# A change to a kernel

A Trainium2 kernel in raw Bass. Each change is traced through the code before it is run; then its result is given, and at the end why.

## The inputs

From the reference program:

~~~python
kernel_name = 'mk_seq_postln_d2_jaxref_r8_f1b02a'
~~~

The reference program's inputs, by name, type and shape:

~~~text
L0_attn_x: float32 [4, 1024, 128]
L0_attn_mask: int32 [4, 256]
L0_attn_Wq: float32 [128, 128]
L0_attn_bq: float32 [128]
L0_attn_Wk: float32 [128, 128]
L0_attn_bk: float32 [128]
L0_attn_Wv: float32 [128, 128]
L0_attn_bv: float32 [128]
L0_attn_Wo: float32 [128, 128]
L0_attn_bo: float32 [128]
L0_ffn_Wq: float32 [128, 2560]
L0_ffn_Wkv: float32 [128, 5120]
L0_ffn_Ws: float32 [128, 40]
L0_ffn_Wd: float32 [128, 40]
L0_ffn_Wo: float32 [64, 640]
L1_attn_Wq: float32 [128, 128]
L1_attn_bq: float32 [128]
L1_attn_Wk: float32 [128, 128]
L1_attn_bk: float32 [128]
L1_attn_Wv: float32 [128, 128]
L1_attn_bv: float32 [128]
L1_attn_Wo: float32 [128, 128]
L1_attn_bo: float32 [128]
L1_ffn_w_r: float32 [128, 1]
L1_ffn_b_r: float32 [1]
L1_ffn_W1: float32 [128, 512]
L1_ffn_b1: float32 [512]
L1_ffn_W2: float32 [512, 128]
L1_ffn_b2: float32 [128]
~~~

## The kernel

This version passes the check below. Parts that the changes do not touch are left out, as marked.

~~~python
import concourse.bass as bass
from concourse import mybir
from contextlib import ExitStack, nullcontext
F32 = mybir.dt.float32
F32R = mybir.dt.float32r
BF16 = mybir.dt.bfloat16
I32 = mybir.dt.int32
ALU = mybir.AluOpType
ACT = mybir.ActivationFunctionType
AX = mybir.AxisListType
P = 128
B, T, D = 4, 1024, 128
NT = T // P
HALF = 512
LN_EPS = 1e-5
H = 16
HD = D // H
ONE = 1
class Steps:
    def __init__(self, eng, sem, base=0):
        self.eng, self.sem, self.base, self.n = eng, sem, base, 0
# ... lines 22 to 25 left out
    def settle(self):
        self.eng.wait_ge(self.sem, self.base + self.n)
# ... lines 28 to 34 left out
def layer_norm_parts(nc, st, y, out, stats, mv, rs, tmp):
    for half in range(2):
        for t in range(4 * half, 4 * half + 4):
            st.done(nc.vector.bn_stats(stats[:, t, :], y[:, t, :]))
        yield
# ... lines 40 to 43 left out
    yield
# ... lines 45 to 49 left out
    for _ in range(3):
# ... lines 51 to 53 left out
        yield
    for half in range(2):
# ... lines 56 to 58 left out
        yield
def layer_norm(nc, st, y, out, stats, mv, rs, tmp):
    st.settle()
    for _ in layer_norm_parts(nc, st, y, out, stats, mv, rs, tmp):
        pass
LN_PARTS = 8
LN_STEPS = 3 * NT + 3 + 9
class Signals:
# ... lines 67 to 69 left out
        def sem(name):
            self.handles.append(self.held.enter_context(self.nc.semaphore(tag + name)))
            return self.handles[-1]
        return sem
    def clear(self, eng):
        numbers = sorted(handle.num for handle in self.handles)
        first = 0
        for n in range(1, len(numbers) + 1):
            if n == len(numbers) or numbers[n] != numbers[n - 1] + 1:
                eng.sem_clear(range(numbers[first], numbers[n - 1] + 1))
                first = n
    def release(self):
        self.held.close()
class Programs:
    def sync(self, body):
        self.sync_body = body
    def gpsimd(self, body):
        self.gpsimd_body = body
    def scalar(self, body):
        self.scalar_body = body
    def tensor(self, body):
        self.tensor_body = body
    def vector(self, body):
        self.vector_body = body
# ... lines 94 to 103 stand in the diff
    pe.wait_ge(judged, 3)
    nc.tensor.matmul(row, good[:, 0:1], ident[:, :], start=True, stop=True).then_inc(judged, 1)
def raise_flag(nc, dve, judged, row, total, count, flag):
    dve.wait_ge(judged, 4)
    nc.vector.reduce_sum(total[0:1, 0:1], row, AX.X).then_inc(judged, 1)
    dve.wait_ge(judged, 5)
    nc.vector.tensor_scalar(flag, total[0:1, 0:1], float(count), None, ALU.is_lt).then_inc(judged, 1)
    dve.wait_ge(judged, 6)
class ExpertFront:
# ... lines 113 to 117 left out
    def __init__(self, nc, ctx, signals, I, tag):
        NH, E, NG = self.NH, self.E, self.NG
        self.nc, self.I, self.tag = nc, I, tag
        held = lambda name, shape: ctx.enter_context(nc.sbuf_tensor(tag + name, shape, F32))
        self.picked, self.xT = held("picked", [P, 2, NT, NH * E]), held("xT", [P, T])
        self.base = self.end = nc.sbuf_base
        sb, sem = self.place, signals.names(tag)
# ... lines 125 to 133 left out
        self.clear, self.x_high, self.x_low, self.steps = map(sem, ("clear", "x_high", "x_low", "steps"))
    def place(self, name, shape, dt=F32):
        tensor = self.nc.alloc_sbuf_tensor_at(self.tag + name, shape, dt, offset=self.end)
# ... lines 137 to 139 left out
        self.end += -(-size // 32) * 32
# ... lines 141 to 155 left out
    def zero_beats(self):
        self.nc.gpsimd.memset(self.beats[:, :, :, :], 0.0).then_inc(self.clear, 1)
# ... lines 158 to 207 left out
def linear_into(nc, x_dram, out, ps, ident, I, place, signals, front):
    ctx = ExitStack()
    with ctx:
        sb = lambda name, shape, dt=F32: ctx.enter_context(nc.sbuf_tensor("a_" + name, shape, dt))
        sem = signals.names("a_")
# ... lines 213 to 268 left out
        def _(sp):
            def load_x(b):
                sp.dma_start(xs[:, b * NT:(b + 1) * NT, :], x_dram[b].rearrange("(t p) c -> p t c", p=P)).then_inc(x_in[b], 16)
            load_x(0)
            sp.dma_start(ident[:, :], I["ident"]).then_inc(ident_in, 16)
            for dst, src in ((wq, "L0_attn_Wq"), (wk, "L0_attn_Wk")):
                sp.dma_start(dst[:, :], I[src]).then_inc(qk_in, 16)
            for dst, src in ((bq, "L0_attn_bq"), (bk, "L0_attn_bk")):
                sp.dma_start(dst[:, :], I[src].rearrange("(p o) -> p o", o=1)).then_inc(qk_in, 16)
            sp.dma_start(wv[:, :, :], I["L0_attn_Wv"]).then_inc(v_in, 16)
            sp.dma_start(bv[:, :], I["L0_attn_bv"]).then_inc(v_in, 16)
            for dst, src in ((heads, "heads"), (spread, "spread")):
                sp.dma_start(dst[:, :], I[src]).then_inc(sel_in, 16)
            sp.dma_start(sel[:, :, :], I["sel"]).then_inc(sel_in, 16)
            sp.dma_start(wo[:, :], I["L0_attn_Wo"]).then_inc(o_in, 16)
            sp.dma_start(bo_all[:, :], I["L0_attn_bo"].rearrange("(o n) -> o n", o=1).broadcast_to([P, D])).then_inc(o_in, 16)
            for b in range(1, B):
                load_x(b)
            front.load_gates(sp)
            for n in range(2):
                front.load_weights(sp, n, n)
# ... lines 290 to 332 left out
        def _(act):
            nc.scalar.preload_act_table(ACT.Exp)
            def piece(n, kind, b, half):
# ... lines 336 to 357 left out
                elif kind == "turn_share":
                    nc.scalar.copy(share_rows[:, cols], bank[0:H, :]).then_inc(used_act, 1)
# ... lines 360 to 382 left out
        def _(pe):
            def piece(n, kind, b, half):
# ... lines 385 to 463 left out
        def _(dve):
# ... lines 465 to 491 left out
            def shares(b):
# ... lines 493 to 496 left out
                nc.vector.tensor_scalar(den[:, :], bank_of(n)[:, 0:NT * H], 1e-6, None, ALU.add).then_inc(used_dve, 1)
# ... lines 498 to 537 left out
            for b in range(B):
                for j in range(NJ):
# ... lines 540 to 546 left out
                    if j == 3 and b:
                        for half in range(2):
                            add_residual(b - 1, half)
                        norm = moment_parts(b - 1)
# ... lines 551 to 555 left out
                    if j == 5 and b == B - 1:
                        front.split_low(dve, 0)
                        dve.wait_ge(*reads(index["gates", b, 1]))
                        dve.wait_ge(front.clear, 1)
# ... lines 560 to 577 left out
def switch_attention(nc, x, out, ps, ident, I, place, signals, past, front, lead, recips, with_max, tag):
# ... lines 579 to 586 left out
    with ctx:
        sb = lambda name, shape, dt=F32: ctx.enter_context(nc.sbuf_tensor(tag + name, shape, dt))
        sem = signals.names(tag)
# ... lines 590 to 618 left out
        w_in, w_low, clear, x_low, steps = front.w_in, front.w_low, front.clear, front.x_low, front.steps
# ... lines 620 to 631 left out
        turn_b, acc_b = ps[:, 2, :], ps[:, 3, :]
# ... lines 633 to 680 left out
        def _(sp):
            if not ready:
                front.load_gates(sp)
                for n in range(2):
                    front.load_weights(sp, n, n)
            for e in range(E):
                at = DH * (e % 2)
                sp.dma_start(wo[at:at + DH, e // 2, :], I["L0_ffn_Wo"][:, e * D:(e + 1) * D]).then_inc(wo_in, 16)
            front.load_weights(sp, 2, 2)
            def batch(b, first, last):
                for h in range(NH):
                    if not (last and h + 3 >= NH):
                        front.load_weights(sp, b * NH + h + 3, (h + 3) % NH)
            batches(sp, batch)
            if lead is not None:
                sp.wait_ge(proj_ps, U * B * NH)
                sp.wait_ge(tok_rdy, TOK0 + NT * B * NH)
                lead.load(sp)
                lead.lay_first(sp)
        @block.gpsimd
        def _(pool):
# ... lines 702 to 706 left out
            nc.gpsimd.memset(ones[:, :], 1.0).then_inc(clear, 1)
# ... lines 708 to 760 left out
        def _(act):
# ... lines 762 to 794 left out
            def copy_acc(n):
                act.wait_ge(pv_done, PV0 + NT * (n + 1))
                act.wait_ge(accT_ps, ACCT0 + n)
                nc.scalar.copy(acc[:, :], acc_b).then_inc(acc_sb, 1)
# ... lines 799 to 889 left out
        def _(pe):
# ... lines 891 to 932 left out
            def turn(n, j):
                for p in range(NT // 2):
                    last = nc.tensor.transpose(turn_b[:, p * P:(p + 1) * P], tok[:, n % 4, j, 2 * p:2 * p + 2, :].rearrange("p a d -> p (a d)"), ident[:, :])
                last.then_inc(turn_ps, 1)
# ... lines 937 to 1080 left out
            pe.wait_ge(clear, 2)
# ... lines 1082 to 1118 left out
        def _(dve):
# ... lines 1120 to 1139 left out
            def reciprocals(n):
                dve.wait_ge(sumT_ps, SUMT0 + n + 1)
                nc.vector.reciprocal(recips[:, bass.ds(n * NT, NT)].rearrange("p (j m) -> p j m", j=4), turn_b[:, 0:2 * P].rearrange("p (m j c) -> p j m c", m=2, j=4)[:, :, :, 0]).then_inc(recip_rdy, 1)
# ... lines 1143 to 1153 left out
            def normalize(n):
# ... lines 1155 to 1157 left out
                nc.vector.tensor_tensor(o[:, :, :].rearrange("p (j f) d -> p f j d", f=2), turn_b.rearrange("p (j f d) -> p f j d", j=4, f=2),
                                        recips[:, bass.ds(n * NT, NT)].rearrange("p (f j) -> p f j", f=2).unsqueeze(3).broadcast_to([P, 2, 4, DH]), ALU.mult).then_inc(o_rdy, 1)
# ... lines 1160 to 1204 left out
            def period(n, b, h, par, before, ahead, start, has_next, projecting, splitting, slots, norm_last, gates_next):
                if gates_next and h == 1:
                    waiting["gates"] = gate_parts(b + 1)
                if norm_last and h == 4:
                    waiting["norm"] = moment_parts(b - 1)
                for p in range(NT // 2):
# ... lines 1211 to 1229 left out
                    if gates_next and (2 <= h <= 5 or h == 1 and p == 3):
                        next(waiting["gates"], None)
                        if h < 5:
                            next(waiting["gates"], None)
                    if norm_last and h in (4, 5) and p % 2:
                        next(waiting["norm"])
# ... lines 1236 to 1241 left out
            dve.wait_ge(clear, 2)
# ... lines 1243 to 1262 left out
def rotary_attention(nc, x, out, ps, ident, I, place, signals, tag):
# ... lines 1264 to 1267 left out
    NP = H // 2
    Z_PIECES = [(kind, half) for half in range(2) for kind in ("turn_out", "project_out")]
    X_PIECES = ([("turn_x", 0), ("turn_x", 1)] + [(kind, half) for kinds in (("q", "q_sw"), ("k", "k_sw")) for half in range(2) for kind in kinds]
                + [("v", 0), ("v", 1)])
    NZ, NX = len(Z_PIECES), len(X_PIECES)
# ... lines 1273 to 1276 left out
    with ctx:
        sb = lambda name, shape, dt=F32: ctx.enter_context(nc.sbuf_tensor(tag + name, shape, dt))
        sem = signals.names(tag)
# ... lines 1280 to 1297 left out
        recips, ok, good, total = sb("recips", [P, B * H * NT]), sb("ok", [P, B * H * NT]), sb("good", [P, 1]), sb("total", [1, 1])
        judged = sem("judged")
# ... lines 1300 to 1302 left out
        w_in, swapped, clear, bias_ps, bias_sb = map(sem, ("w_in", "swapped", "clear", "bias_ps", "bias_sb"))
        x_in, filled, used, rope_steps = map(sem, ("x_in", "filled", "used", "rope_steps"))
# ... lines 1305 to 1308 left out
        acc_b = [ps[:, 4, :], ps[:, 5, :]]
# ... lines 1310 to 1316 left out
        def z_index(b, k):
            return NX + (NZ + NX) * b + k
# ... lines 1319 to 1337 left out
        def _(sp):
# ... lines 1339 to 1358 left out
            sp.wait_ge(clear, 4)
# ... lines 1360 to 1375 left out
        def _(pool):
            pool.sem_inc(vg_rdy, ONE)
            nc.gpsimd.memset(ones[:, :], 1.0).then_inc(clear, 1)
# ... lines 1379 to 1383 left out
            nc.gpsimd.memset(vg[:, :, :, :, :], 0.0).then_inc(clear, 1)
            nc.gpsimd.memset(qpad[:, :, :, :].bitcast(F32), 0.0).then_inc(clear, 1)
            pool.wait_ge(clear, 3)
            nc.gpsimd.memset(vg[:, :, :, :, HD:HD + 1], 1.0).then_inc(clear, 1)
            pool.wait_ge(bias_sb, 3)
            pool.wait_ge(clear, 4)
            def residual(b):
                pool.wait_ge(used, z_index(b, NZ))
                nc.gpsimd.tensor_tensor(xb[:, :, :], x[:, bass.ds(b * NT, NT), :], b_all[:, 1, :].unsqueeze(1).broadcast_to([P, NT, D]), ALU.add).then_inc(xb_rdy, 1)
            def batch(b, first, last):
                pool.wait_ge(used, z_index(b, 0))
# ... lines 1395 to 1403 left out
        def _(act):
            act.sem_inc(exp_rdy, ONE)
            nc.scalar.preload_act_table(ACT.Exp)
            with act.Fori(0, B * NP) as pair:
                for kt in range(NT):
                    step = pair * NT + kt
                    act.wait_ge(pv_done, ONE + VC - 1 + step)
                    for s in range(2):
                        act.wait_ge(score_ps, ONE + SC + 2 * step + s + 1)
                        nc.scalar.activation(probs[:, kt % 2, s, :], score_b[s], ACT.Exp, scale=float(HD) ** -0.5).then_inc(exp_rdy, 1)
        @block.tensor
        def _(pe):
# ... lines 1416 to 1418 left out
            pe.wait_ge(clear, 1)
# ... lines 1420 to 1423 left out
            for j in range(2):
                nc.tensor.matmul(ps[:, 1 + j, 0:D], ones[0:1, 0:P], rows[:, 2 + j, :], start=True, stop=True).then_inc(bias_ps, 1)
            pe.wait_ge(bias_sb, 3)
            def piece(index, kind, half, b):
# ... lines 1428 to 1437 left out
                if kind == "turn_out" and half == 0:
                    pe.wait_ge(ao_rdy, ONE + 2 * NP * (b + 1))
# ... lines 1440 to 1470 left out
            def scores(b, i, first, pieces_before):
# ... lines 1472 to 1476 left out
                if with_max and kt == 0:
                    pe.wait_ge(exp_rdy, ONE + 2 * step)
                    pe.wait_ge(used, z_index(b, 0) + pieces_before)
# ... lines 1480 to 1490 left out
            def products(b, i):
                par, pp, kt, pair = i // STEPS % 2, i // NT % (G // 2), i % NT, i // NT
                pe.wait_ge(exp_rdy, ONE + 2 * (b * BS + i) + 2)
                if kt == 0:
                    pe.wait_ge(acc_sb, ONE + b * NP + max(pair - 1, 0 if isinstance(b, int) and b == 0 else -1))
# ... lines 1496 to 1501 left out
            def turn(b, pair):
                n = b * NP + pair
                pe.wait_ge(acc_sb, ONE + n + 1)
                pe.wait_ge(ao_rdy, ONE + 2 * n)
                for j in range(4):
                    last = nc.tensor.transpose(accT_b[:, j * P:(j + 1) * P], acc[:, pair % 2, j * P:(j + 1) * P], ident[:, :])
                last.then_inc(accT_ps, 1)
            for k, (kind, half) in enumerate(X_PIECES):
                piece(k, kind, half, 0)
            pe.wait_ge(used, NX)
            pe.sem_inc(filled, NZ)
# ... lines 1513 to 1530 left out
        def _(dve):
# ... lines 1532 to 1535 left out
            nc.vector.tensor_copy(b_col[:, :], ps[:, 0, 0:4]).then_inc(bias_sb, 1)
            for j in range(2):
                nc.vector.tensor_copy(b_all[:, j, :], ps[:, 1 + j, 0:D]).then_inc(bias_sb, 1)
            dve.wait_ge(bias_sb, 3)
            dve.wait_ge(w_in, W_IN)
            def piece(index, kind, half, b):
# ... lines 1542 to 1569 left out
            def norm(b):
                dve.wait_ge(used, z_index(b + 1, NZ) if not (isinstance(b, int) and b == B - 1) else z_index(B, NZ) - NX)
                st = Steps(dve, norm_steps, ONE + NORM_STEPS * b)
                layer_norm(nc, st, y, out[:, bass.ds(b * NT, NT), :], stats, mv, rs, tmp)
                st.settle_apart()
                assert st.n == NORM_STEPS, st.n
# ... lines 1576 to 1582 left out
            def copy_acc(b, pair):
                dve.wait_ge(pv_done, ONE + VC + NT * (b * NP + pair + 1))
                nc.vector.tensor_copy(acc[:, pair % 2, :], acc_b[pair % 2]).then_inc(acc_sb, 1)
# ... lines 1586 to 1598 left out
            dve.wait_ge(used, NX)
            dve.sem_inc(used, NZ)
            def batch(b, first, last):
                at = pieces(b, first, last)
                for i in range(BS):
# ... lines 1604 to 1611 left out
                    if i in at:
                        piece(*at[i])
                    if i == NORM_AT and not first:
                        norm(b - 1)
            batches(dve, batch)
            copy_acc(B - 1, NP - 1)
            normalize(B - 1, NP - 1)
            for k, (kind, half) in enumerate(Z_PIECES):
                piece(z_index(B, k) - NX, kind, half, B - 1)
            norm(B - 1)
class ExpertTail:
    PIECES = [("turn", half, c) for half in range(2) for c in range(3)]
    PIECES = PIECES[0:3] + [("project", 0, None)] + PIECES[3:6] + [("project", 1, None)]
# ... lines 1625 to 1630 left out
    def multiply(self, pe, k, bank):
        nc, (kind, half, c) = self.nc, self.PIECES[k]
        if kind == "turn":
# ... lines 1634 to 1638 left out
        else:
            for j in range(4):
                for c, n_rows in enumerate(self.rows):
                    last = nc.tensor.matmul(bank[:, j * P:(j + 1) * P], self.zT[0:n_rows, c, j * P:(j + 1) * P], self.wo[0:n_rows, c, :], start=(c == 0), stop=(c == 2))
        return last
    def take(self, dve, k, bank):
        nc, (kind, half, c) = self.nc, self.PIECES[k]
        if kind == "turn":
# ... lines 1647 to 1652 left out
    def norm(self, dve):
        st = Steps(dve, self.norm_steps)
        layer_norm(self.nc, st, self.y, self.out[:, (B - 1) * NT:B * NT, :], *self.norm_tiles)
        st.settle()
class RotaryLead:
    G = 4
    PIECES = ([("turn_x", 0), ("turn_x", 1)] + [(kind, half) for kinds in (("q", "q_sw"), ("k", "k_sw")) for half in range(2) for kind in kinds]
# ... lines 1660 to 1662 left out
    COUNTS = B * 8 * NT
    def __init__(self, nc, signals, x, ps, ident, I, tag):
        self.nc, self.x, self.I, self.ident, self.bank = nc, x, I, ident, ps[:, 0, :]
        self.base = self.end = nc.sbuf_base
        self.tag = tag
        sem, sb = signals.names(tag), self.place
# ... lines 1669 to 1674 stand in the diff
        self.split = sb("split", [P, 4, T], F32R)
        self.keys = sb("keys", [P, 2, T], F32R)
        self.queries = sb("queries", [P, 2, T], F32R)
        self.vg = [sb("vg0", [P, NT, self.G, 32])]
        self.v = sb("v", [P, B * NT, D])
        self.needs = self.end - 4 * (B - 1) * NT * D
# ... lines 1681 to 1683 left out
        self.needs_later = self.end
        self.heads = nc.dram_tensor(tag + "heads", [B, 2, H, 4, HD, T], F32).ap()
        self.q_in, self.k_in, self.v_in, self.clear = map(sem, ("q_in", "k_in", "v_in", "clear"))
        self.filled, self.used, self.rope_steps = map(sem, ("filled", "used", "rope_steps"))
        self.vg_rdy, self.laid_out, self.laid_first = map(sem, ("vg_rdy", "laid_out", "laid_first"))
        self.staged = [sem("staged0"), sem("staged1")]
    def place(self, name, shape, dt=F32):
        tensor = self.nc.alloc_sbuf_tensor_at(self.tag + name, shape, dt, offset=self.end)
# ... lines 1692 to 1694 left out
        self.end += -(-size // 32) * 32
# ... lines 1696 to 1698 left out
        I, b_col, b_all = self.I, self.b_col, self.b_all
# ... lines 1700 to 1717 left out
    def lay_out(self, sp, b, groups, laid, js=(0, 1)):
# ... lines 1719 to 1734 left out
        kind, half = self.PIECES[k]
# ... lines 1736 to 1740 left out
        if kind in ("q", "q_sw", "k", "k_sw"):
# ... lines 1742 to 1752 left out
        kind, half = self.PIECES[k]
# ... lines 1754 to 1762 left out
        elif kind in ("q", "k"):
# ... lines 1764 to 1774 left out
    def values(self, pool):
        nc, vg = self.nc, self.vg[0]
        pool.sem_inc(self.vg_rdy, ONE)
        nc.gpsimd.memset(vg[:, :, :, :], 0.0).then_inc(self.clear, 1)
        pool.wait_ge(self.clear, 1)
        nc.gpsimd.memset(vg[:, :, :, HD:HD + 1], 1.0).then_inc(self.clear, 1)
        pool.wait_ge(self.clear, 2)
# ... lines 1782 to 1784 left out
def rotary_led(nc, x, ps, ident, place, signals, lead, tail, ahead, recips, flag, tag):
# ... lines 1786 to 1789 left out
    NP = H // 2
    Z_PIECES = [(kind, half) for half in range(2) for kind in ("turn_out", "project_out")]
    X_PIECES = lead.PIECES
    NZ, NX, NE = len(Z_PIECES), len(X_PIECES), len(tail.PIECES)
    TURN = 3
    NORM_AT = 14
    NU = 3
# ... lines 1797 to 1799 left out
    with ctx:
        sb = lead.place
        sem = signals.names(tag)
# ... lines 1803 to 1811 left out
        ok, good, total = sb("ok", [P, lead.COUNTS + B * H * NT]), sb("good", [P, 1]), sb("total", [1, 1])
        lead.kept_from = lead.end
        out = sb("r3", [P, B * NT, D])
        judged = sem("judged")
        clear, filled, used, rope_steps = lead.clear, lead.filled, lead.used, lead.rope_steps
# ... lines 1817 to 1819 left out
        unit_b = [ps[:, 2 * k:2 * k + 2, :] for k in range(NU)]
        acc_b, piece_b = ps[:, 6, :], ps[:, 7, :]
# ... lines 1822 to 1825 left out
        def z_index(b, k):
            return NX + NE - NZ + (NZ + NX) * b + k
# ... lines 1828 to 1845 left out
        def _(sp):
            def stage(b, g):
                sp.wait_ge(score_ps, ONE + SC * (b * NG + g))
                lead.stage(sp, b, g)
            lead.lay_out(sp, 0, (1, NG), laid_out)
            def batch(b, first, last):
                sp.wait_ge(laid_out, ONE + 16 * 8 * (b + 1))
                if not first:
                    stage(b, 0)
                stage(b, 1)
                stage(b, 2)
                if not last:
                    lead.lay_out(sp, b + 1, (0, NG), laid_out, (0,))
                stage(b, 3)
                if not last:
                    lead.lay_out(sp, b + 1, (0, NG), laid_out, (1,))
            batches(sp, batch)
            ahead(sp)
        @block.gpsimd
        def _(pool):
            nc.gpsimd.memset(vg[1][:, :, :, :], 0.0).then_inc(clear, 1)
            pool.wait_ge(clear, 3)
            nc.gpsimd.memset(vg[1][:, :, :, HD:HD + 1], 1.0).then_inc(clear, 1)
            pool.wait_ge(clear, 4)
            def residual(b):
                pool.wait_ge(used, z_index(b, NZ))
                nc.gpsimd.tensor_tensor(xb[:, :, :], x[:, bass.ds(b * NT, NT), :], b_all[:, 1, :].unsqueeze(1).broadcast_to([P, NT, D]), ALU.add).then_inc(xb_rdy, 1)
            def batch(b, first, last):
                pool.wait_ge(used, NX if first else z_index(b, 0))
                for g in range(1 if first else 0, NG):
                    pool.wait_ge(pv_done, ONE + STEPS * (b * NG + g))
                    for hh in range(G):
                        at = (g * G + hh) * HD
                        nc.gpsimd.tensor_copy(vg[g % 2][:, :, hh, 0:HD], v[:, bass.ds(b * NT, NT), at:at + HD]).then_inc(vg_rdy, 1)
                    if g == 2:
                        residual(b)
            batches(pool, batch)
        @block.scalar
        def _(act):
            act.sem_inc(exp_rdy, ONE)
            for step in range(B * BS):
                act.wait_ge(pv_done, ONE + STEPS - 3 + step)
                for c in range(2):
                    u = 2 * step + c
                    act.wait_ge(score_ps, ONE + SC + u + 1)
                    nc.scalar.activation(probs[:, step % 4, c, :, :], unit_b[u % NU], ACT.Exp, scale=float(HD) ** -0.5).then_inc(exp_rdy, 1)
        @block.tensor
        def _(pe):
            pe.sem_inc(score_ps, ONE + SC)
            pe.sem_inc(pv_done, ONE + STEPS)
            def piece(index, kind, half, b, turned=0):
                bank = piece_b
                if turned:
                    pe.wait_ge(ao_rdy, ONE + 2 * turned)
                pe.wait_ge(used, index)
                c = half * HALF
                if kind == "turn_out" and half == 0:
                    pe.wait_ge(ao_rdy, ONE + 2 * NP * (b + 1))
                if kind in ("q", "q_sw", "k", "k_sw"):
                    w = {"q": wq, "q_sw": wq_sw, "k": wk, "k_sw": wk_sw}[kind]
                    last = nc.tensor.matmul(bank, w[:, :], xT[:, c:c + HALF], start=True, stop=True)
                if kind == "tail":
                    tail.multiply(pe, half, bank).then_inc(filled, 1)
                    return
                for j in range(4):
                    t, cols = 4 * half + j, bank[:, j * P:(j + 1) * P]
                    if kind == "turn_x":
                        last = nc.tensor.transpose(cols, x[:, b * NT + t, :], ident[:, :])
                    elif kind == "turn_out":
                        last = nc.tensor.transpose(cols, ao[:, t, :], ident[:, :])
                    elif kind == "v":
                        last = nc.tensor.matmul(cols, xT[:, t * P:(t + 1) * P], wv[:, :], start=True, stop=True)
                    elif kind == "project_out":
                        last = nc.tensor.matmul(cols, aoT[:, t * P:(t + 1) * P], wo[:, :], start=True, stop=True)
                last.then_inc(filled, 1)
            def score_unit(step, c):
# ... lines 1922 to 1930 left out
                for s in range(2):
                    at = 32 * (2 * pp + s)
                    last = nc.tensor.matmul(unit_b[u % NU][:, s, :], keys[at:at + 32, par, kt * P:(kt + 1) * P], queries[at:at + 32, par, c * HALF:(c + 1) * HALF], start=True, stop=True)
                last.then_inc(score_ps, 1)
            def products(b, i):
# ... lines 1936 to 1939 left out
                if kt == 0:
                    pe.wait_ge(acc_sb, ONE + b * NP + pair)
                for s in range(2):
                    for half in range(2):
                        at = 64 * s + 32 * half
                        last = nc.tensor.matmul(acc_b[at:at + 32, :], vg[par][:, kt, 2 * pp + s, :], probs[:, kt % 4, half, s, :],
                                                start=(kt == 0), stop=(kt == NT - 1))
                last.then_inc(pv_done, 1)
            def turn(b, pair, index):
                n = b * NP + pair
                pe.wait_ge(acc_sb, ONE + n + 1)
                pe.wait_ge(used, index)
                pe.wait_ge(ao_rdy, ONE + 2 * n)
                for j in range(4):
                    last = nc.tensor.transpose(piece_b[:, j * P:(j + 1) * P], acc[:, pair % 2, j * P:(j + 1) * P], ident[:, :])
                last.then_inc(accT_ps, 1)
            pe.wait_ge(used, NX)
            def batch(b, first, last):
                at = pieces(b, first, last)
                for i in range(BS):
# ... lines 1960 to 1966 left out
                    if i % NT == TURN and not (first and i == TURN):
                        turn(*((b, i // NT - 1) if i > TURN else (b - 1, NP - 1)), (NX if first else z_index(b, 0)) + sum(j < i for j in at))
                    if i in at:
                        piece(*at[i], turned_at(b, i))
            score_unit(0, 0)
# ... lines 1972 to 1981 stand in the diff
            dve.sem_inc(ao_rdy, ONE)
            dve.sem_inc(norm_steps, ONE)
            def piece(index, kind, half, b):
# ... lines 1985 to 2014 left out
            def norm(b):
                dve.wait_ge(used, z_index(b + 1, NZ) if not (isinstance(b, int) and b == B - 1) else z_index(B, NZ) - NX)
                st = Steps(dve, norm_steps, ONE + NORM_STEPS * b)
                layer_norm(nc, st, y, out[:, bass.ds(b * NT, NT), :], stats, mv, rs, tmp)
                st.settle_apart()
                assert st.n == NORM_STEPS, st.n
            def copy_acc(b, pair):
                dve.wait_ge(pv_done, ONE + STEPS + NT * (b * NP + pair + 1))
                nc.vector.tensor_copy(acc[:, pair % 2, :], acc_b).then_inc(acc_sb, 1)
            def normalize(b, pair):
                n = b * NP + pair
# ... lines 2026 to 2034 left out
            dve.wait_ge(used, NX)
            def batch(b, first, last):
                at = pieces(b, first, last)
                for i in range(BS):
                    before = (b, i // NT - 1) if i >= NT else (b - 1, NP - 1)
# ... lines 2040 to 2043 left out
                    if i in at:
                        piece(*at[i])
                    if i == NORM_AT and not first:
                        norm(b - 1)
                    if i == TAIL_NORM and first:
                        dve.wait_ge(used, NX + NE)
                        tail.norm(dve)
# ... lines 2051 to 2062 stand in the diff
        self.w1, self.w2 = sb("w1", [P, 4 * P]), sb("w2", [P, 4, D])
        self.b1, self.b2 = sb("b1", [P, 4]), sb("b2", [P, D])
        self.wr, self.br = sb("wr", [P, P]), sb("br", [P, 1])
        self.r_in, self.w1_in, self.w2_in, self.b2_in = map(sem, ("r_in", "w1_in", "w2_in", "b2_in"))
    def load(self, sp, I):
        sp.dma_start(self.wr[:, :], I["L1_ffn_w_r"]).then_inc(self.r_in, 16)
        sp.dma_start(self.br[:, :], I["L1_ffn_b_r"].rearrange("(o n) -> o n", o=1).broadcast_to([P, 1])).then_inc(self.r_in, 16)
        sp.dma_start(self.w1[:, :], I["L1_ffn_W1"]).then_inc(self.w1_in, 16)
# ... lines 2071 to 2077 stand in the diff
    ctx = ExitStack()
    with ctx:
# ... lines 2080 to 2085 stand in the diff
        hid = sb("hid", [P, NB, T])
        shifts, kept = sb("shifts", [P, NT, D]), sb("kept", [P, 2, NT, D])
        y, yo = sb("y", [P, 2, NT, D]), sb("yo", [P, 2, NT, D])
        stats, mv, rs, shift = sb("stats", [P, NT, 6]), sb("mv", [P, NT, 2]), sb("rs", [P, NT]), sb("shift", [P, NT])
        tmp = sb("tmp", [P, 2, NT])
        assert kept_from is None or nc.sbuf_base <= kept_from
        r_in, w1_in, w2_in, b2_in = weights.r_in, weights.w1_in, weights.w2_in, weights.b2_in
# ... lines 2093 to 2097 left out
        piece_b = [ps[:, 0, :], ps[:, 1, :]]
        hid_b = [ps[:, i:i + 2, :].rearrange("p a n -> p (a n)") for i in (2, 4)]
        blk_b = [ps[:, 6, :], ps[:, 7, :]]
        MOMENT_STEPS, NEWTON_STEPS = 2 * NT + 2, 14
        block = ctx.enter_context(place)
        @block.sync
        def _(sp):
            if kept_from is None:
                weights.load(sp, I)
            for b in range(B - 1):
                sp.wait_ge(normed, NT * (b + 1))
                sp.dma_start(out_dram[b].rearrange("(t p) c -> p t c", p=P), yo[:, b % 2, :, :]).then_inc(out_done[b], 16)
            last = out_dram[B - 1].rearrange("(t p) c -> p t c", p=P)
            sp.wait_ge(normed, NT * B - NT // 2)
            sp.dma_start(last[:, NT // 2:, :], yo[:, (B - 1) % 2, NT // 2:, :]).then_inc(out_done[B - 1], 16)
            sp.wait_ge(norm_steps, 10 + NT // 2)
            sp.dma_start(last[:, 0:NT // 2, :], yo[:, (B - 1) % 2, 0:NT // 2, :]).then_inc(out_done[B - 1], 16)
            for b in range(B - 1):
                sp.wait_ge(out_done[b], 16)
            sp.wait_ge(out_done[B - 1], 16 * 2)
        @block.gpsimd
        def _(pool):
            if past is not None:
                past.clear(pool)
# ... lines 2122 to 2150 left out
        def _(act):
# ... lines 2152 to 2192 left out
                    finish_norm(b - 1)
            act.wait_ge(norm_steps, 10)
            act.wait_ge(out_done[B - 3], 16)
# ... lines 2196 to 2202 stand in the diff
                        pe.wait_ge(col_sb, b)
                    if b and half == 1:
                        pe.wait_ge(row_sb, 2 * b)
# ... lines 2206 to 2219 left out
            def expand(b, n):
                if NB * b + n >= 2:
                    pe.wait_ge(hid_sb, NB * b + n - 1)
                if b == 0 and n == 0:
                    pe.wait_ge(w1_in, 16 * 2)
                for s in range(0, T, HALF):
                    last = nc.tensor.matmul(hid_b[n % 2][:, s:s + HALF], w1[:, n * P:(n + 1) * P], xT[:, b % 2, s:s + HALF], start=True, stop=True)
                last.then_inc(hid_ps, 1)
            def contract(b):
# ... lines 2229 to 2231 left out
                for half in range(2):
                    if b:
                        pe.wait_ge(y_rdy, NT * (b - 1) + NT // 2 * (half + 1))
                    for j in range(4):
                        t = 4 * half + j
                        for n in range(NB):
# ... lines 2238 to 2250 stand in the diff
                expand(b, 3)
                if b + 1 < B:
# ... lines 2253 to 2259 stand in the diff
                dve.wait_ge(col_sb, b + 1)
                dve.wait_ge(row_sb, 2 * b + 2)
                if b:
# ... lines 2263 to 2302 left out
            def last_norm(b):
# ... lines 2304 to 2309 left out
                    st.link(nc.vector.scalar_tensor_tensor(rs[:, :], half_step, 1.5, rs[:, :], ALU.add, ALU.mult))
                st.link(nc.vector.scalar_tensor_tensor(shift[:, :], mv[:, :, 0], -1.0, rs[:, :], ALU.mult, ALU.mult))
                assert st.n == 10, st.n
# ... lines 2313 to 2319 stand in the diff
                st = Steps(dve, moments, MOMENT_STEPS * b)
                for half in range(2):
                    gather(b, half)
# ... lines 2323 to 2332 stand in the diff
    held = ExitStack()
    with held:
# ... lines 2335 to 2341 stand in the diff
        block = held.enter_context(nc.Block())
# ... lines 2343 to 2348 stand in the diff
                meet(sp, 2)
                depth.sync_body(sp)
# ... lines 2351 to 2358 stand in the diff
                meet(pool, 2)
                depth.gpsimd_body(pool)
                meet(pool, 3)
# ... lines 2362 to 2367 stand in the diff
                meet(act, 2)
                depth.scalar_body(act)
                meet(act, 3)
# ... lines 2371 to 2376 stand in the diff
                meet(pe, 2)
                depth.tensor_body(pe)
                meet(pe, 3)
# ... lines 2380 to 2385 stand in the diff
                meet(dve, 2)
                depth.vector_body(dve)
                meet(dve, 3)
    with nc.Block() as block:
        @block.gpsimd
        def _(pool):
            signals.clear(pool)
    signals.release()
def program(nc, I, out_dram):
    ctx = ExitStack()
    with ctx:
        ps = ctx.enter_context(nc.psum_tensor("banks", [P, 8, HALF], F32))
        ident = ctx.enter_context(nc.sbuf_tensor("ident", [P, P], F32))
        flag = ctx.enter_context(nc.sbuf_tensor("flag", [1, 4], I32))
        r1 = ctx.enter_context(nc.sbuf_tensor("r1", [P, B * NT, D], F32))
        r2 = ctx.enter_context(nc.sbuf_tensor("r2", [P, B * NT, D], F32))
        linear, middle, depth = (Signals(nc) for _ in range(3))
        with ExitStack() as held:
# ... lines 2404 to 2440 stand in the diff
    row, col = np.arange(P)[:, None], np.arange(P)[None, :]
    same_head = row // HD == col // HD
# ... lines 2443 to 2449 left out
    spread = (np.arange(H)[:, None] == np.arange(D)[None, :] // HD).astype(np.float32)
# ... lines 2451 to 2458 left out
def value_columns(w):
    import numpy as np
    by_column = np.asarray(w).reshape(-1, H, HD).transpose(0, 2, 1)
# ... lines 2462 to 2495 left out
~~~

## The check

Each version is built for the chip and then run in the instruction-level simulator with its race detector on. The run must end, and the outputs must be finite and agree with the reference within bounds. A version can fail by a data race, a semaphore race, a deadlock, NaN or inf, wrong values, a read of memory that it has not written, or a refusal by the build. The simulator fills memory that was never written with NaN and refuses most reads of bytes that still belong to an earlier tile.

## Change 1, to the kernel above

~~~diff
--- before.py
+++ after.py
@@ -94,10 +94,12 @@
 SAFE_LOW, SAFE_HIGH = 1e-18, 1e18
 def only_if(eng, flag):
     return eng.If(eng.value_load(flag[0:1, 2:3], min_val=0, max_val=1))
-def count_safe(nc, dve, judged, recips, ok, good):
+def safe_parts(nc, dve, judged, recips, ok, good):
     nc.vector.tensor_scalar(ok, recips, SAFE_LOW, None, ALU.is_ge).then_inc(judged, 1)
+    yield
     dve.wait_ge(judged, 1)
     nc.vector.scalar_tensor_tensor(ok, recips, SAFE_HIGH, ok, ALU.is_le, ALU.mult).then_inc(judged, 1)
+    yield
     dve.wait_ge(judged, 2)
     nc.vector.reduce_sum(good[:, 0:1], ok, AX.X).then_inc(judged, 1)
 def turn_counts(nc, pe, judged, good, ident, row):
@@ -1669,6 +1671,7 @@
         self.wq, self.wk, self.wv, self.wo, self.wq_sw, self.wk_sw = (sb(n, [P, D]) for n in ("wq", "wk", "wv", "wo", "wq_sw", "wk_sw"))
         self.b_col = sb("b_col", [P, 4])
         self.b_all = sb("b_all", [P, 2, D])
+        self.spared = self.end - self.base
         self.cos, self.sin = sb("cos", [P, T]), sb("sin", [P, T])
         self.xT = sb("xT", [P, T])
         self.rot, self.part = sb("rot", [P, HALF]), sb("part", [P, HALF])
@@ -1972,10 +1975,16 @@
             batches(pe, batch)
             for back in (2, 1):
                 products(B - 1, BS - back)
-            turn(B - 1, NP - 1, z_index(B, 0) - NX)
-            turn_counts(nc, pe, judged, good, ident, unit_b[0][0:1, 0, 0:P])
-            for k, (kind, half) in enumerate(Z_PIECES):
-                piece(z_index(B, k) - NX, kind, half, B - 1, B * NP)
+            def left():
+                turn(B - 1, NP - 1, z_index(B, 0) - NX)
+                yield
+                for k, (kind, half) in enumerate(Z_PIECES):
+                    piece(z_index(B, k) - NX, kind, half, B - 1, B * NP)
+                    yield
+                turn_counts(nc, pe, judged, good, ident, acc_b[0:1, 0:P])
+                pe.wait_ge(used, z_index(B, NZ) - NX)
+                pe.wait_ge(judged, 5)
+            return left()
         @block.vector
         def _(dve):
             dve.sem_inc(acc_sb, ONE)
@@ -2051,12 +2060,15 @@
             batches(dve, batch)
             copy_acc(B - 1, NP - 1)
             normalize(B - 1, NP - 1)
-            count_safe(nc, dve, judged, recips[:, :], ok[:, :], good)
-            for k, (kind, half) in enumerate(Z_PIECES):
-                piece(z_index(B, k) - NX, kind, half, B - 1)
-                if k == 1:
-                    raise_flag(nc, dve, judged, unit_b[0][0:1, 0, 0:P], total, P * (lead.COUNTS + B * H * NT), flag[0:1, 2:3])
-            norm(B - 1)
+            def left():
+                counted = safe_parts(nc, dve, judged, recips[:, :], ok[:, :], good)
+                for k, (kind, half) in enumerate(Z_PIECES):
+                    next(counted, None)
+                    piece(z_index(B, k) - NX, kind, half, B - 1)
+                raise_flag(nc, dve, judged, acc_b[0:1, 0:P], total, P * (lead.COUNTS + B * H * NT), flag[0:1, 2:3])
+                yield
+                norm(B - 1)
+            return left()
     return out
 class DepthWeights:
     def __init__(self, sb, sem):
@@ -2071,7 +2083,7 @@
         sp.dma_start(self.b1[:, :], I["L1_ffn_b1"]).then_inc(self.w1_in, 16)
         sp.dma_start(self.b2[:, :], I["L1_ffn_b2"].rearrange("(o n) -> o n", o=1).broadcast_to([P, D])).then_inc(self.b2_in, 16)
         sp.dma_start(self.w2[:, :, :], I["L1_ffn_W2"].rearrange("(n p) c -> p n c", p=P)).then_inc(self.w2_in, 16)
-def depth_lead(nc, x, out_dram, ps, ident, I, place, signals, past, weights, kept_from, tag):
+def depth_lead(nc, x, out_dram, ps, ident, I, place, signals, past, weights, kept_from, spared, tag):
     FF = 512
     NB = FF // P
     K = T // 2
@@ -2080,6 +2092,8 @@
         sb = lambda name, shape, dt=F32: ctx.enter_context(nc.sbuf_tensor(tag + name, shape, dt))
         sem = signals.names(tag)
         w1, w2, b1, b2, wr, br = weights.w1, weights.w2, weights.b1, weights.b2, weights.wr, weights.br
+        if kept_from is not None:
+            sb("spared", [P, spared // 4])
         xT = sb("xT", [P, 2, T])
         w_row, w_col, ge = sb("w_row", [P, 2, T]), sb("w_col", [P, 2, NT]), sb("ge", [P, 2, T])
         count, sel, weight = sb("count", [P, NT]), sb("sel", [P, 2, NT]), sb("weight", [P, 2, NT])
@@ -2196,7 +2210,7 @@
             for t in range(NT // 2, NT):
                 nc.scalar.activation(yo[:, (B - 1) % 2, t, :], y[:, (B - 1) % 2, t, :], ACT.Identity, bias=shift[:, t:t + 1], scale=rs[:, t:t + 1]).then_inc(normed, 1)
         @block.tensor
-        def _(pe):
+        def _(pe, left=iter(())):
             def turn_x(b):
                 for half in range(2):
                     if b and half == 0:
@@ -2238,13 +2252,21 @@
                             last = nc.tensor.matmul(blk_b[half][:, j * P:(j + 1) * P], hid[:, n, t * P:(t + 1) * P], w2[:, n, :], start=(n == 0), stop=(n == NB - 1))
                     last.then_inc(blk_ps, 1)
             turn_x(0)
+            next(left, None)
             router_row(0)
+            next(left, None)
             router_column(0)
             for b in range(B):
                 expand(b, 0)
+                if b == 0:
+                    next(left, None)
+                    expand(0, 1)
+                    for _ in left:
+                        pass
                 if b + 1 < B:
                     turn_x(b + 1)
-                expand(b, 1)
+                if b:
+                    expand(b, 1)
                 if b + 1 < B:
                     router_row(b + 1)
                 expand(b, 2)
@@ -2253,7 +2275,7 @@
                     router_column(b + 1)
                 contract(b)
         @block.vector
-        def _(dve):
+        def _(dve, left=iter(())):
             def choose(b):
                 dve.wait_ge(col_ps, b + 1)
                 nc.vector.tensor_copy(w_col[:, b % 2, :], piece_b[0][:, 0:NT]).then_inc(col_sb, 1)
@@ -2313,7 +2335,10 @@
                 dve.wait_ge(out_done[b - 2], 16)
                 for t in range(NT // 2):
                     st.done(nc.vector.tensor_scalar(yo[:, b % 2, t, :], y[:, b % 2, t, :], mv[:, t, 0:1], rs[:, t:t + 1], ALU.subtract, ALU.mult))
+            next(left, None)
             choose(0)
+            for _ in left:
+                pass
             for b in range(B):
                 if b + 1 < B:
                     choose(b + 1)
@@ -2323,10 +2348,12 @@
                     moment_stats(b, st, half)
                 moment_guess(b, st)
             last_norm(B - 1)
-def redo_all(nc, r1, r2, out_dram, ps, ident, I, past, flag):
+def redo_all(nc, r1, r2, out_dram, ps, ident, I, pasts, flag):
     signals = Signals(nc)
     sem = signals.names("redo_")
-    met = sem("met")
+    met, cleared = sem("met"), sem("cleared")
+    for past in pasts:
+        past.release()
     expert, rotary, depth = Programs(), Programs(), Programs()
     with nc.sbuf_tensor("redo_recips", [P, RotaryLead.COUNTS], F32) as recips:
         switch_attention(nc, r1, r2, ps, ident, I, nullcontext(expert), signals, None, None, None, recips, True, "b_redo_")
@@ -2335,7 +2362,7 @@
         r3 = held.enter_context(nc.sbuf_tensor("redo_r3", [P, B * NT, D], F32))
         rotary_attention(nc, r2, r3, ps, ident, I, nullcontext(rotary), signals, "c_redo_")
         weights = DepthWeights(lambda name, shape: held.enter_context(nc.sbuf_tensor("d_redo_" + name, shape, F32)), sem)
-        depth_lead(nc, r3, out_dram, ps, ident, I, nullcontext(depth), signals, None, weights, None, "d_redo_")
+        depth_lead(nc, r3, out_dram, ps, ident, I, nullcontext(depth), signals, None, weights, None, 0, "d_redo_")
         def meet(eng, count):
             eng.drain().then_inc(met, 1)
             eng.wait_ge(met, 5 * count)
@@ -2343,6 +2370,7 @@
         @block.sync
         def _(sp):
             with only_if(sp, flag):
+                sp.wait_ge(cleared, 1)
                 expert.sync_body(sp)
                 meet(sp, 1)
                 rotary.sync_body(sp)
@@ -2351,8 +2379,11 @@
                 meet(sp, 3)
         @block.gpsimd
         def _(pool):
-            past.clear(pool)
+            for past in pasts:
+                past.clear(pool)
+            pool.drain().then_inc(cleared, 1)
             with only_if(pool, flag):
+                pool.wait_ge(cleared, 1)
                 expert.gpsimd_body(pool)
                 meet(pool, 1)
                 rotary.gpsimd_body(pool)
@@ -2362,6 +2393,7 @@
         @block.scalar
         def _(act):
             with only_if(act, flag):
+                act.wait_ge(cleared, 1)
                 expert.scalar_body(act)
                 meet(act, 1)
                 rotary.scalar_body(act)
@@ -2371,6 +2403,7 @@
         @block.tensor
         def _(pe):
             with only_if(pe, flag):
+                pe.wait_ge(cleared, 1)
                 expert.tensor_body(pe)
                 meet(pe, 1)
                 rotary.tensor_body(pe)
@@ -2380,6 +2413,7 @@
         @block.vector
         def _(dve):
             with only_if(dve, flag):
+                dve.wait_ge(cleared, 1)
                 expert.vector_body(dve)
                 meet(dve, 1)
                 rotary.vector_body(dve)
@@ -2404,37 +2438,38 @@
             recips = held.enter_context(nc.sbuf_tensor("recips", [P, RotaryLead.COUNTS + B * H * NT], F32))
             front = ExpertFront(nc, held, middle, I, "b_")
             linear_into(nc, I["L0_attn_x"], r1, ps, ident, I, nc.Block(), linear, front)
-            expert, rotary = Programs(), Programs()
+            expert, rotary, ending = Programs(), Programs(), Programs()
             lead = RotaryLead(nc, middle, r2, ps, ident, I, "c_")
             tail = switch_attention(nc, r1, r2, ps, ident, I, nullcontext(expert), middle, linear, front, lead, recips[:, 0:lead.COUNTS], False, "b_")
             r3 = rotary_led(nc, r2, ps, ident, nullcontext(rotary), middle, lead, tail, lambda sp: weights.load(sp, I), recips, flag, "c_")
             weights = DepthWeights(lambda name, shape: lead.place("d_" + name, shape), depth.names("d_"))
+            linear.release()
+            depth_lead(nc, r3, out_dram, ps, ident, I, nullcontext(ending), depth, None, weights, lead.kept_from, lead.spared, "d_")
             with nc.Block() as block:
                 @block.sync
                 def _(sp):
                     expert.sync_body(sp)
                     rotary.sync_body(sp)
+                    ending.sync_body(sp)
                 @block.gpsimd
                 def _(pool):
                     expert.gpsimd_body(pool)
                     rotary.gpsimd_body(pool)
+                    ending.gpsimd_body(pool)
                 @block.scalar
                 def _(act):
                     expert.scalar_body(act)
                     rotary.scalar_body(act)
+                    ending.scalar_body(act)
                 @block.tensor
                 def _(pe):
                     expert.tensor_body(pe)
-                    rotary.tensor_body(pe)
+                    ending.tensor_body(pe, rotary.tensor_body(pe))
                 @block.vector
                 def _(dve):
                     expert.vector_body(dve)
-                    rotary.vector_body(dve)
-            linear.release()
-            depth_lead(nc, r3, out_dram, ps, ident, I, nc.Block(), depth, middle, weights, lead.kept_from, "d_")
-            middle.release()
-        redo_all(nc, r1, r2, out_dram, ps, ident, I, depth, flag)
-        depth.release()
+                    ending.vector_body(dve, rotary.vector_body(dve))
+        redo_all(nc, r1, r2, out_dram, ps, ident, I, (middle, depth), flag)
 def constants():
     import numpy as np
     ident = np.eye(P, dtype=np.float32)
~~~

### Trace

1. Hunks in order.
- `count_safe` becomes the generator `safe_parts`: three DVE ops, two yields, semaphore `judged`.
- `RotaryLead.spared`: the bytes from `wq` through `b_all`.
- Rotary PE tail becomes `left()`: the last `turn` and four Z pieces (bank 7), then `turn_counts` moved from bank 0 to `acc_b` (bank 6), plus waits on `used` and `judged` 5.
- Rotary DVE tail becomes `left()`: counts between pieces, `raise_flag`, a yield, `norm(B - 1)`.
- `depth_lead` takes `spared` and reserves it first; its PE and DVE bodies interleave `left`; `expand(0, 1)` moves before `turn_x(1)`.
- `redo_all` takes two pasts, releases them early, and adds `cleared`.
- `program` puts depth in the same Block as expert and rotary, so the barrier before depth goes away.

2. Python mechanics. `Programs.tensor` and `Programs.vector` store the body, and `ending.tensor_body(pe, rotary.tensor_body(pe))` runs all rotary PE batches before passing the generator on. The redo path calls `depth.tensor_body(pe)` and gets `iter(())`. In the rotary closures `piece_b` is `ps[:, 7, :]`; in depth it is banks 0 and 1. The names do not mix.

3. PE order in the merged stream: `turn_x(0)`; `turn(3, 7)`; `router_row(0)`; Z piece 0; `router_column(0)`; `expand(0,0)`; Z piece 1; `expand(0,1)`; Z pieces 2 and 3; `turn_counts`; two waits; `turn_x(1)`.
DVE order: `copy_acc`, `normalize`; count op 1, piece 0; op 2, piece 1; op 3, piece 2; piece 3; `raise_flag`; `choose(0)`; `norm(3)`; `choose(1)`.

4. Is there a cycle? DVE `normalize` needs `accT_ps` from `turn`, which has only `turn_x(0)` in front of it; that skips its `if b` waits. `router_row(0)` needs xT copied, and the printed DVE order gives `choose` only after the pieces, so any dependency of `router_row(0)` on `choose(0)` would be a cycle. `choose(0)` itself starts with `dve.wait_ge(col_ps, b + 1)`, so the router must already run ahead of it. `row_sb` is waited on by DVE, so another engine raises it. `expand` waits only when `NB * b + n >= 2`; for n = 0 and 1 it has no `hid_sb` wait. PE `turn_counts` waits `judged` 3, raised by op 3 before DVE piece 2. `raise_flag` waits 4 from that matmul; PE waits 5 from the reduce. No circle.

5. The third `next(counted, None)` runs the wait for 2 and the reduce, then ends; the fourth returns None. Total of `judged`: 3, 4 (PE), 5, 6. Agrees with the waits.

6. PSUM. Banks 0 and 1 (`unit_b[0]`), 2-3 and 4-5 are read by Act exponentials. `turn_x(0)` and `expand` overwrite them. Some wait lines of rotary's `products` are omitted here, but a product consumes `probs` of its step, and in the printed rotary version it waits `exp_rdy`; the last products are issued before `left`. Hence all exponentials are complete before PE reaches bank 0.
Bank 6: `turn_counts` writes after `turn` waited `acc_sb, ONE + n + 1`, which follows the last `copy_acc`. `contract(0)` uses banks 6 and 7: closed by `pe.wait_ge(judged, 5)` and `pe.wait_ge(used, z_index(B, NZ) - NX)`. By the Trainium skill's PSUM page, a bank × quadrant shared by two engines has to be guarded by semaphore; here it is. Moving the counts out of bank 0 is needed, because depth now owns that bank.

7. SBUF overlay. `lead.base = nc.sbuf_base`; expert's tensors leave their stack before `depth_lead`, so depth starts at the same base. `spared` protects `wo` (Z projection) and `b_all`.
Offsets past `spared` for lead: cos/sin 0–8192, xT to 12288, rot/part to 16384, split to 32768, keys to 40960, queries to 49152, vg0 to 53248, v to 69632.
Depth: xT 0–8192, w_row to 16384, ge to about 24640, hid from about 24800 to 41184, shifts, kept, y, then yo ending near 69856, stats and the rest near 70240.

8. Among the depth writes that happen while rotary is unfinished are xT, w_row, w_col, ge and hid, touching cos through the first bytes of queries. Rotary's remaining work reads, among others, `ao`, `aoT`, `acc`, `xb`, `y`, `wo`, `recips`, `ok`. Cos, sin, rot, split, keys and queries were last used to form batch 3's scores, the last of which precede the last exponentials and products. These writers act only after PE's depth matmuls, so the chain orders them. Bytes past v (yo's tail, stats) are written by the norm stage, after `norm(3)` in the DVE stream.

9. `assert ... nc.sbuf_base <= kept_from`: depth grows by about 4 KiB, while `kept_from` lies past v and past probs (4·2·2·512 floats, 32 KiB). It holds.

10. r3 reads. `turn_x(0)` reads batch 0, normed in batch 1; later DVE increments that PE waits on follow that norm's settling (the body of `settle_apart` is left out). `turn_x(3)` needs `norm(3)`: it has `pe.wait_ge(col_sb, b)` with b = 3, raised by `choose(2)`, after `norm(3)` on DVE. `turn_x(1)` and `turn_x(2)` read batches normed earlier. `norm(3)` itself waits for all of `used`.

11. Semaphore reuse. `linear.release()` precedes `depth_lead`, so depth semaphores may take linear's numbers, and linear is cleared by Pool inside this same Block (expert gets `linear` as `past`; the clear line is left out). Could a depth increment come before the clear? Pool's memset of `ones` raises `clear`, and PE and DVE both have `wait_ge(clear, 2)`; depth comes after two full phases that depend on Pool. With the clear at the start of Pool's body, it is ordered. `depth.names("d_")` of the weights were taken before the release, so their DMA semaphores are separate numbers.

12. `redo_all`: `met, cleared` are taken before `past.release()`, so they share no number with middle or depth. Pool clears both, then `pool.drain().then_inc(cleared, 1)`; all five engines wait `cleared` 1 inside `only_if`. The Block boundary orders the clears after the main phase's waits. The final Block clears redo's own numbers. Depth no longer clears middle, having `past` None, so nothing is cleared while in use.

13. Redo with `expand(0, 1)` early: it reads `xT[:, 0]`, writes banks 4-5, and raises `hid_ps` in the same order. An Act that first takes the batch-1 turn only waits a little longer; PE does not wait on it there.

14. Removed barrier, SP side: `ending.sync_body` starts with `sp.wait_ge(normed, NT * (b + 1))`, and weights are loaded by `ahead(sp)` into places past r3. Weight readers wait, as in `pe.wait_ge(w1_in, 16 * 2)`.

15. Forecast. No fault found. The riskiest access is depth's writing over rotary's memory and banks without a barrier, closed by `spared`, the `acc_b` move and the two waits ending PE's `left`. What remains is the unprinted `settle_apart` and the clear's position. A pass is expected.

Verdict before the run: it passes the check (chance of passing: 82 in 100).

### Result

The version passed the check.

## Why change 1 passed

A near version deadlocked:

~~~text
DeadlockException: Deadlock detected!
simulate(): machine quiescent with 35 timeline(s) still parked — deadlock:
  core 0 I-16046: parked on SemWait { wait: SyncWait { sync_type: semaphore, id: 197, ant_name: Some("d_col_sb"), wait_mode: sem_ge_imm, wait_value: Some(1), wait_reg: None }, receive_overhead_ns: 29 }
  core 0 I-1741: parked on SemWait { wait: SyncWait { sync_type: semaphore, id: 208, ant_name: Some("d_normed"), wait_mode: sem_ge_imm, wait_value: Some(8), wait_reg: None }, receive_overhead_ns: 0 }
[cut]
~~~

From that version to this one:

~~~diff
--- before.py
+++ after.py
@@ -2259,15 +2259,16 @@
             for b in range(B):
                 expand(b, 0)
-                next(left, None)
+                if b == 0:
+                    next(left, None)
+                    expand(0, 1)
+                    for _ in left:
+                        pass
                 if b + 1 < B:
                     turn_x(b + 1)
-                next(left, None)
-                expand(b, 1)
-                next(left, None)
+                if b:
+                    expand(b, 1)
                 if b + 1 < B:
                     router_row(b + 1)
                 expand(b, 2)
-                for _ in left:
-                    pass
                 expand(b, 3)
                 if b + 1 < B:
~~~

The place most easily broken is PE's interleaving against the vector queue. On DVE, `next(left, None)` before `choose(0)` runs to the first yield: all four Z pieces and `raise_flag`, which needs `dve.wait_ge(judged, 4)`. That fourth increment comes from PE's `turn_counts`, the last matmul in `left`. Only then does `choose(0)` raise `col_sb`. PE's `turn_x(1)` begins with `pe.wait_ge(col_sb, b)`, b = 1. So every matmul of PE's `left`, `turn_counts` included, must be issued before `turn_x(1)`. Here `for _ in left:` under `if b == 0:` does that; `expand(0, 1)` moves ahead as filler, and at b = 0, for n = 0 and 1, `expand` has no `hid_sb` wait.

The near version made three `next(left, None)` calls before `turn_x(1)`: `turn`, Z piece 0, Z piece 1. Pieces 2 and 3 and `turn_counts` stood behind it. PE waited for `col_sb`, and DVE could not get past Z piece 2 (the wait lines of its `piece` are left out), which stands ahead of its wait for `judged` 4: a closed circle. The message shows a wait on `d_col_sb` for 1, likely PE's in `turn_x(1)`. The wait on `d_normed` for 8 is SP's first store, stuck as a consequence. The deciding rule is from the code: an in-order queue cannot pass a wait whose increment depends on its own later instructions.

On a chip. No chip run of this version is shown, and a pass in the simulator leaves that open.

The trace in hindsight. The forecast was right. Step 3's two orders decide it, yet step 4 closes "No circle" without testing `turn_x(1)`'s wait for `col_sb` 1, the one wait that fixes where `left` must end; step 10 uses that line only with b = 3, for data order. False in step 4: "`expand` waits only when `NB * b + n >= 2`"; `expand(0, 0)` also has `pe.wait_ge(w1_in, 16 * 2)`, harmless here. Also in step 4, "`row_sb` is waited on by DVE, so another engine raises it" does not follow: DVE waits on `col_sb` too, which its own `tensor_copy` in `choose` raises, and the line that raises `row_sb` is left out. Resting on left-out lines, among others: step 6 (the waits in rotary's `products`), step 8 (what `choose` writes and what rotary's remaining work reads), step 9 (declaration of `probs`), step 10 (`settle_apart`), step 11 (place of linear's clear), step 13 (Act's order). The pass settles these doubts for the simulated run only; whether that run took the redo branch is not shown. The byte offsets of step 7 recount correctly.

To carry over. When one phase's leftover work is interleaved into the next phase on two engines, find the first wait in the new phase that the other engine meets only after its own leftovers, and check that every leftover instruction it depends on is issued before that wait.
